# A change to a kernel

A Trainium2 kernel in raw Bass. Each change is traced through the code before it is run; then its result is given, and at the end why.

## The inputs

From the reference program:

~~~python
kernel_name = 'mk_xattn_ffn_d1_seqx_r4_3c2c3c'
~~~

The reference program's inputs, by name, type and shape:

~~~text
x: float32 [16, 256, 256]
ctx_1024: float32 [16, 256, 256]
L0_xattn_ifgate_w: float32 [16, 768]
L0_xattn_ifgate_b: float32 [16]
L0_xattn_outnorm_w: float32 [256]
L0_ffn_w1_w: float32 [1024, 256]
L0_ffn_w1_s: float32 [1024]
L0_ffn_w2_w: float32 [1024, 256]
L0_ffn_w2_s: float32 [1024]
L0_ffn_h1_w: float32 [1024, 1024]
L0_ffn_h1_s: float32 [1024]
L0_ffn_h2_w: float32 [1024, 1024]
L0_ffn_h2_s: float32 [1024]
L0_ffn_w3_w: float32 [256, 1024]
L0_ffn_w3_s: float32 [256]
~~~

## The kernel

This version passes the check below. Parts that the changes do not touch are left out, as marked.

~~~python
from contextlib import ExitStack
import numpy as np
import concourse.bass as bass
from concourse import mybir
ALU = mybir.AluOpType
ACT = mybir.ActivationFunctionType
AX = mybir.AxisListType
F32 = mybir.dt.float32
F32R = mybir.dt.float32r
BF16 = mybir.dt.bfloat16
I32 = mybir.dt.int32
P = 128
BATCH, SEQ, DIM = 16, 256, 256
HEADS, DH = 8, 32
HID = 1024
TILES = SEQ // P
CH = DIM // P
KH = HID // P
ROWGRP = P // DH
DV = DH + 1
STRIP = 32
STRIPS = P // STRIP
CAP = 15.0
# ... lines 24 to 27 left out
W = 2
PAIRS = BATCH // W
NT = W * SEQ
Q = W * TILES
BH = W * HEADS
UNIT = 1024
# ... lines 34 to 38 left out
UNITS = UNIT_W3 + KH * DIM // UNIT
COLS = UNITS * UNIT
LOADS = ((0, 2), (0, 2), (1, 2), (1, 2), (1, 1), (1, 3), (2, 4), (2, 4), (3, 2))
LAYERS = 4
GELU = 4
STAGE = 4
RAW = 4
# ... lines 46 to 54 stand in the diff
MIX_STEPS = 8 + RSQRT_STEPS + 1
GATE_STEPS = 3
SCAN_STEPS = 6
# ... lines 58 to 61 left out
def build(nc, x, x_t, ctx_tok, ctx_t, gate_w, gate_b, outnorm_w, w_cols, scales, w3_s, out):
    with ExitStack() as stack:
        def sb(name, shape, dt=F32):
            return stack.enter_context(nc.sbuf_tensor(name, shape, dt))
        def sem(name):
# ... lines 67 to 79 stand in the diff
        work = sb("work", [P, GELU, NT])
        xs = [sb(f"xs{n}", [P, Q, DIM]) for n in range(2)]
        z = sb("z", [P, Q, DIM])
        zT_buf = sb("zT", [P, CH, NT])
        ctxT_buf = sb("ctxT", [P, CH, NT])
        v_aug = sb("v_aug", [P, Q, HEADS, DV])
        rows = sb("rows", [ROWS, SEQ])
        state = sb("state", [P, W * HEADS * DV])
        num = sb("num", [P, Q * HEADS * DV])
        cols = sb("cols", [P, TILES, ROWS])
        e_cols = sb("e_cols", [P, TILES, 2, BH])
        floor = sb("floor", [P, W, TILES, HEADS])
# ... lines 92 to 98 stand in the diff
        ident_half = num[:, 672:672 + P // 2].bitcast(BF16)
        future_half = num[:, 736:736 + P // 2].bitcast(BF16)
        gw_plain = w3s_b[:].rearrange("p (c g) -> p c g", g=2 * ROW_FLOOR)
        gain_b = sb("gain_b", [P, DIM])
# ... lines 103 to 109 stand in the diff
        stats = sb("stats", [P, Q, 6])
        mv = sb("mv", [P, Q, 2])
        minus_mean = sb("minus_mean", [P, Q])
        moments = sb("moments", [P, 2, Q])
        nw = sb("nw", [P, 4, Q])
        rms = sb("rms", [P, 4, Q * HEADS])
        den = sb("den", [P, 2, Q * HEADS])
        inexact = sb("inexact", [P, UNITS])
        inexact_sum = sb("inexact_sum", [P, 1])
        general = sb("general", [1, 1], I32)
        ones = sb("ones", [P, 1])
        ps_f = stack.enter_context(nc.psum_tensor("ps_f", [P, 4, NT], F32))
        ps_a = stack.enter_context(nc.psum_tensor("ps_a", [P, 4, NT], F32))
# ... lines 123 to 128 left out
        s_gain = sem("s_gain")
        s_gw = sem("s_gw")
        s_gw_plain = sem("s_gw_plain")
# ... lines 132 to 138 stand in the diff
        s_square = sem("s_square")
        s_gained = sem("s_gained")
        s_floored = sem("s_floored")
# ... lines 142 to 173 left out
        s_ctxT = [sem(f"s_ctxT{n}") for n in range(2)]
# ... lines 175 to 179 left out
        s_xT = sem("s_xT")
        s_xT_centred = sem("s_xT_centred")
# ... lines 182 to 194 stand in the diff
        s_mall = [sem(f"s_mall{n}") for n in range(W)]
        s_colT = sem("s_colT")
# ... lines 197 to 225 left out
        s_mm = sem("s_mm")
# ... lines 227 to 236 left out
        def first(j):
            return isinstance(j, int) and j == 0
        def zT(j):
            return work[:, 0:CH] if first(j) else zT_buf[:]
        def ctxT(j):
            return work[:, CH:2 * CH] if first(j) else ctxT_buf[:]
        def moment_spread(k):
            per_token = z[:].rearrange("p q d -> p (q d)").rearrange("p (k t q) -> p k q t", k=2, q=Q)[:, k]
            return per_token.rearrange("p (o q) t -> p o q t", o=1).to_broadcast([P, CH, Q, P])
        def by_tile(a):
# ... lines 247 to 257 stand in the diff
        mixed = z[:].rearrange("p q d -> p (q d)")
        keys_part = zT_buf[0:GATE_COLS, 0, 0:SEQ]
        CENTRED = (2, 3)
        def gate_of(j):
            return ps_a[:, 3, 0:SEQ] if isinstance(j, int) and j == 1 else gate_out
        def x1_first(q):
            return ps_f[:, q, 0:DIM]
# ... lines 265 to 278 left out
        def reuse(eng, semaphore, value):
            if not (isinstance(value, int) and value <= 0):
                eng.wait_ge(semaphore, value)
        def score_tiles(b):
            return decay[:, b * HEADS * SEQ:(b + 1) * HEADS * SEQ].rearrange("p (c r n) -> p c r n", c=CH, r=ROWGRP)
        def decay_of(b, h, t):
            at = ((b * HEADS + h) * TILES + t) * P
# ... lines 286 to 288 left out
        def weights_in(eng, layer):
            eng.wait_ge(s_wgt[layer], 16 * sum(n == layer for n, _ in LOADS))
# ... lines 291 to 306 left out
        def _(sp):
            def load_z(j):
                if j > W:
                    sp.wait_ge(s_zTe, j)
                else:
                    sp.wait_ge(s_zT, j)
# ... lines 313 to 320 left out
            def load_xT(j):
                sp.wait_ge(s_farmm, j)
                sp.dma_start(zT(j), x_t[j]).then_inc(s_xT, 16)
            def load_ctxT(j):
                reuse(sp, s_qk, W * j if j > 1 else 0)
                sp.dma_start(ctxT(j), ctx_t[j]).then_inc(s_ctxT[j % 2], 16)
            def load_v(j):
                reuse(sp, s_pv, Q * j)
                reuse(sp, s_kwt, j)
                sp.dma_start(v_aug[:], ctx_tok[j]).then_inc(s_v, 16)
# ... lines 331 to 336 stand in the diff
                    reuse(sp, s_mall[b], 16 * (j - 1))
                sp.dma_start(m_rows, m_row).then_inc(s_mst, 16)
            def spread_max(j):
# ... lines 340 to 345 left out
                for b in range(W):
                    part = slice(b * HEADS, (b + 1) * HEADS)
# ... lines 348 to 364 left out
            def load_raw(n):
                if n < RAW:
                    sp.wait_ge(s_mix, MIX_STEPS * (PAIRS - 1))
# ... lines 368 to 371 left out
            sp.dma_start(gw_in, gate_w).then_inc(s_gw, 16)
# ... lines 373 to 377 left out
            sp.dma_start(gain_b[:], outnorm_w.to_broadcast([P, DIM])).then_inc(s_gain, 16)
# ... lines 379 to 381 left out
            sp.wait_ge(s_gate, 2)
            sp.dma_start(w3s_b[:], w3_s.to_broadcast([P, DIM])).then_inc(s_w3s, 16)
            load_v(1)
            keep_x1(0)
            for i in range(PAIRS):
                j, g = i + 1, i + 2
                if j < PAIRS and j > 1:
                    load_x(j)
                if g < PAIRS:
                    load_z(g)
                    load_ctxT(g)
# ... lines 393 to 398 stand in the diff
                    keep_rows(g)
                    spread_max(g)
                if i == PAIRS - 2:
                    for n in range(COMPARED_BEFORE_LAST + RAW):
                        load_raw(n)
                if i == PAIRS - 1:
# ... lines 405 to 412 left out
            sp.wait_ge(s_x1kept, 16 * PAIRS)
            sp.wait_ge(s_out, 16 * PAIRS)
            def general_path(i):
# ... lines 416 to 419 left out
                for q, u in enumerate(ORDER):
# ... lines 421 to 424 left out
                    else:
                        sp.wait_ge(s_mm, 2 * KH * g + q - 2 * STAGE + 1)
# ... lines 427 to 436 left out
        def _(pool):
            pool.memset(gb_in[:], 0.0).then_inc(s_gb0, 1)
            def load_weights(loads):
                for n in loads:
                    layer, units = LOADS[n]
                    start = sum(u for _, u in LOADS[:n]) * UNIT
                    part = slice(start, start + units * UNIT)
                    pool.dma_start(wgt[:, part], w_cols[:, part]).then_inc(s_wgt[layer], 16)
            def place_gate_weights():
                pool.wait_ge(s_gw, 16)
                pool.wait_ge(s_gw_plain, 1)
                dst = gw_plain.rearrange("p c (k e) -> p c k e", k=2)[:, :, :, HEADS:2 * HEADS]
# ... lines 449 to 469 stand in the diff
                reuse(pool, s_z2T, j)
                for b in range(W):
# ... lines 472 to 474 left out
            def first_gain():
# ... lines 476 to 478 left out
                for q, ready in enumerate((s_near_first, s_num_first, s_near, s_num)):
# ... lines 480 to 495 left out
            pool.affine_select(out=head_mask[:], in_=head_mask[:], compare_op=ALU.is_ge, fill=0.0, base=0,
                               pattern=[[0, CH], [-DH, ROWGRP], [0, DV]], channel_multiplier=1).then_inc(s_ident, 1)
            pool.wait_ge(s_ident, 7)
            pool.affine_select(out=head_mask[:], in_=head_mask[:], compare_op=ALU.is_ge, fill=0.0, base=DH - 1,
# ... lines 500 to 502 left out
            pool.tensor_copy(ident_half, ident[:]).then_inc(s_half_const, 1)
            pool.tensor_copy(future_half, future[:]).then_inc(s_half_const, 1)
# ... lines 505 to 511 stand in the diff
            load_weights((5, 6, 7, 8))
            for j in range(1, PAIRS):
                weigh_keys(j)
            def general_path(i):
                pool.sem_inc(s_alone, 1)
# ... lines 517 to 528 stand in the diff
                    act.wait_ge(s_zT_first, 1)
                    act.activation(zT(j)[:, 0], source[:, 0], ACT.Copy).then_inc(s_zTe_first, 1)
# ... lines 531 to 554 stand in the diff
                if j >= 2:
                    act.wait_ge(s_num, j)
                if j == 1:
                    act.wait_ge(s_num, 1)
                act.activation(f_row, rows[ROW_FLOOR:GATE_COLS], ACT.Exp, scale=-CAP).then_inc(s_gact, 1)
                act.wait_ge(s_gact, GATE_STEPS * j + 2)
                act.activation(f_row, f_row, ACT.Ln, bias=1.0).then_inc(s_gact, 1)
# ... lines 562 to 572 left out
            def decays(j, b):
                for n in range(CH * b, CH * (b + 1)):
                    act.wait_ge(s_mask, MASK_STEPS * j + n + 1)
                    part = decay[:, n * ROWGRP * SEQ:(n + 1) * ROWGRP * SEQ]
                    act.activation(part, part, ACT.Exp, scale=-1.0).then_inc(s_exp, 1)
            def first_decays(c):
                act.wait_ge(s_mask, 2 * c + 2)
                part = decay[:, c * ROWGRP * SEQ:(c + 1) * ROWGRP * SEQ]
                act.activation(part, part, ACT.Exp, scale=-1.0).then_inc(s_exp, 1)
            def masked_decays(bank):
                act.wait_ge(s_spread, HEADS // 2 + bank + 1)
                for h in (2 * bank, 2 * bank + 1):
                    for t in range(TILES):
                        row = ROW_G + HEADS + h
                        last = act.activation(decay_of(1, h, t), spread_out(h)[:, t * P:(t + 1) * P], ACT.Exp,
                                              scale=-1.0, bias=cols[:, t, row:row + 1])
                if bank % 2:
                    last.then_inc(s_exp, 1)
            def first_near(b, done):
                act.wait_ge(s_pv, TILES * (b + 1))
                near = value_out(0, b, 0)
                act.activation(num[:].rearrange("p (b t e) -> p b t e", b=W, t=TILES)[:, b, 0], near, ACT.Copy).then_inc(done, 1)
# ... lines 595 to 601 left out
            def take_near(j):
                dst = num[:].rearrange("p (b t e) -> p b t e", b=W, t=TILES)[:, :, 0]
                act.wait_ge(s_pv, Q * j + W)
                act.activation(dst, ps_a[:, 2:4, 0:HEADS * DV], ACT.Copy).then_inc(s_near, 1)
            def root(n, logs, v, y):
# ... lines 607 to 609 left out
                act.activation(y, logs, ACT.Exp, scale=-0.5).then_inc(s_root, 1)
            def keep_keys_part():
                act.wait_ge(s_keys_part, 1)
                act.activation(keys_part, gate_of(1)[0:GATE_COLS], ACT.Copy).then_inc(s_keys_kept, 1)
            def centre_first():
                act.wait_ge(s_mean, 1)
                for q in CENTRED:
                    act.activation(z2[:, q], x1_first(q), ACT.Identity, bias=minus_mean[:, q:q + 1]).then_inc(s_centred, 1)
            def scale_first():
                act.wait_ge(s_norm_root, 1)
                for n, q in enumerate(CENTRED):
                    act.wait_ge(s_centred, n + 1)
                    act.activation(z2[:, q], z2[:, q], ACT.Copy, scale=nw[:, 3, q:q + 1]).then_inc(s_z2_scaled, 1)
            def take_z2T(j):
                if first(j):
                    act.wait_ge(s_z2T_first, 1)
                    act.activation(z2_hi[:, 0], ps_a[:, 0], ACT.Copy).then_inc(s_z2hi_first, 1)
                    act.wait_ge(s_z2T, 1)
                    act.activation(z2_hi[:, 1], ps_a[:, 1], ACT.Copy).then_inc(s_z2hi, 1)
                    return
                act.wait_ge(s_z2T, j + 1)
                act.activation(z2_hi, ps_a[:, 0:CH], ACT.Copy).then_inc(s_z2hi, 1)
            def silu(i, m):
                bank = (turn_of(i) + 2 * m) % 4
                act.wait_ge(s_a, KH * i + m + 1)
                act.activation(work[:, m % 2], ps_f[:, bank], ACT.Silu, scale=scl[:, 0, m:m + 1]).then_inc(s_silu, 1)
            def hi_1(i, m):
                act.wait_ge(s_hf, KH * i + m + 1)
                act.activation(h_hi[0][:, m], work[:, 2 + m % 2], ACT.Copy).then_inc(s_hi1, 1)
            def gelu(i, layer, m):
                n = 2 * KH * i + KH * layer + m
                act.wait_ge(s_mm, n + 1)
                if layer == 0 and m < GELU:
                    act.wait_ge(s_lo1, KH * i + KH)
                else:
                    act.wait_ge(s_lo, n - GELU + 1)
# ... lines 646 to 653 stand in the diff
                for m in range(KH):
                    silu(i, m)
                    if m >= 1:
# ... lines 657 to 662 left out
                    for b in range(W):
                        decays(j, b)
                for m in range(KH):
# ... lines 666 to 678 stand in the diff
                    if g_stage and m == 7:
                        take_cols(g)
                if a_stage:
                    take_z2T(j)
            act.dma_start(xs[0][:, TILES:Q], x[0][:, TILES:Q]).then_inc(s_x_first[1], 16)
            act.dma_start(ctxT(0), ctx_t[0]).then_inc(s_ctxT[0], 16)
# ... lines 685 to 695 left out
            first_decays(0)
            masked_decays(0)
# ... lines 698 to 704 stand in the diff
            take_zT(1)
            root(1, rms[:, 1, 0:Q * HEADS], rms[:, 0, 0:Q * HEADS], rms[:, 3, 0:Q * HEADS])
# ... lines 707 to 722 left out
        def _(dve):
            count = {}
            def link(chain, base, ins):
                count[chain] = count.get(chain, 0) + 1
                ins.then_inc(chain, 1)
                dve.wait_ge(chain, base + count[chain])
# ... lines 729 to 746 left out
            def first_norm_stats(src):
# ... lines 748 to 754 left out
                dve.tensor_scalar(nw[:, 0, 0:Q], mv[:, :, 1], LN_EPS, None, ALU.add).then_inc(s_var, 1)
            def first_norm_apply(root, src, dst, done):
                dve.wait_ge(s_root, root + 1)
                newton(nw, Q)
                for q in range(Q):
                    dve.tensor_scalar(dst[:, q], src[:, q], mv[:, q, 0:1], nw[:, 3, q:q + 1], ALU.subtract, ALU.mult).then_inc(done, 1)
                dve.wait_ge(done, Q)
            def norm_stats(chain, j, src):
                base = NORM_STEPS * j - NORM_STEPS
# ... lines 764 to 787 left out
            def norm_1_apply(j):
                if plain(j):
                    dve.wait_ge(s_zT, j)
                norm_apply(j, xs[j], z, s_z)
            def keep_moments(j):
                reuse(dve, s_moments_out, 16 * (j - W))
                dve.tensor_copy(moments[:, 0], mv[:, :, 0])
                dve.tensor_copy(moments[:, 1], nw[:, 3, 0:Q]).then_inc(s_moments, 1)
            def norm_in_place(j):
                dve.wait_ge(s_moments_in, 16 * (j - W) + 16)
                dve.wait_ge(s_xT, 16 * (j - W) + 16)
# ... lines 799 to 817 stand in the diff
                f = f_row
                dve.tensor_tensor_scan(f, f, f, 0.0, ALU.add, ALU.max).then_inc(s_scan, 1)
            def shift_g(j):
# ... lines 821 to 823 left out
                g = rows[ROW_G:ROW_G + BH]
                dve.scalar_tensor_tensor(g, g, CAP, f, ALU.mult, ALU.add).then_inc(s_scan, 1)
# ... lines 826 to 836 left out
            def offsets(j):
# ... lines 838 to 840 left out
                dve.tensor_tensor(rows[ROW_FLOOR:GATE_COLS], f, m, ALU.subtract).then_inc(s_scan, 1)
                dve.tensor_scalar(rows[ROW_CHUNK:ROWS, 0:P], g[:, 0:P], c, None, ALU.subtract).then_inc(s_scan, 1)
                dve.tensor_scalar(rows[ROW_CHUNK:ROWS, P:SEQ], m[:, P:SEQ], -1.0, c, ALU.mult, ALU.add).then_inc(s_scan, 1)
# ... lines 844 to 853 left out
            def masks(j):
                dve.wait_ge(s_cols, j + 1)
                for b in range(W):
                    dve.wait_ge(s_mall[b], 16 * j)
                    for c in range(CH):
                        for h in range(c * ROWGRP, (c + 1) * ROWGRP):
                            for t in range(TILES):
                                part = decay_of(b, h, t)
# ... lines 862 to 884 left out
            def take_far(j):
# ... lines 886 to 888 left out
                dve.tensor_tensor(far, ps_a[:, 0:W, 0:HEADS * DV].rearrange("p b (h d) -> p b h d", d=DV), u, ALU.mult)\
                   .then_inc(s_far, 1)
            def take_num(j):
                dve.wait_ge(s_far, j + 1)
                dve.wait_ge(s_pv, Q * j + Q)
                dst = num[:].rearrange("p (b t e) -> p b t e", b=W, t=TILES)[:, :, 1]
                dve.tensor_tensor(dst, ps_a[:, 2:4, 0:HEADS * DV], state[:].rearrange("p (b n) -> p b n", b=W), ALU.add)\
# ... lines 896 to 902 stand in the diff
                far = state[:].rearrange("p (b n) -> p b n", b=W)[:, b]
                dve.tensor_tensor(dst, value_out(0, b, 1), far, ALU.add).then_inc(s_num if b else s_num_first, 1)
                dve.wait_ge(s_num if b else s_num_first, 1)
            def first_reduce(t):
# ... lines 907 to 909 left out
                link(s_lead, 0, dve.tensor_reduce(sums, squares, AX.X, ALU.add))
            def first_residual():
                dve.wait_ge(s_zT, 2)
                for q in range(Q):
                    at = slice(q * HEADS, (q + 1) * HEADS)
# ... lines 915 to 918 left out
            def keep_first_x1(half):
                dve.wait_ge(s_mixed, Q)
                dve.wait_ge(s_x1, Q)
                at = slice(half * TILES, (half + 1) * TILES)
                dve.tensor_tensor(xs[0][:, at], z[:, at], xs[0][:, at], ALU.add).then_inc(s_resid, 1 + half)
            def first_norm_2_stats():
# ... lines 925 to 931 left out
                dve.tensor_scalar(nw[:, 0, 0:Q], mv[:, :, 1], LN_EPS, None, ALU.add).then_inc(s_var, 1)
                dve.tensor_scalar(minus_mean[:], mv[:, :, 0], -1.0, None, ALU.mult).then_inc(s_mean, 1)
            def first_norm_2_apply():
                dve.wait_ge(s_root, 3)
                newton(nw, Q, s_norm_root)
                for q in range(Q):
                    if q not in CENTRED:
                        dve.tensor_scalar(z2[:, q], x1_first(q), mv[:, q, 0:1], nw[:, 3, q:q + 1], ALU.subtract, ALU.mult).then_inc(s_z2_first, 1)
            def first_divide():
# ... lines 941 to 944 left out
                dve.scalar_tensor_tensor(den[:, 0], den[:, 0], BACKEND_EPS,
                                         floor[:].rearrange("p b t h -> p (b t h)"), ALU.add, ALU.max).then_inc(s_floored, 1)
                dve.wait_ge(s_floored, 1)
                link(s_lead, 0, dve.reciprocal(den[:, 1], den[:, 0]))
            def first_mix():
                link(s_lead, 0, dve.tensor_tensor(rms[:, 2], rms[:, 2], den[:, 1], ALU.mult))
                link(s_lead, 0, dve.scalar_tensor_tensor(rms[:, 2], rms[:, 2], 1.0 / DH, den[:, 1], ALU.mult, ALU.mult))
                dve.tensor_scalar(rms[:, 0], rms[:, 2], RMS_EPS, None, ALU.add).then_inc(s_var, 1)
# ... lines 953 to 955 left out
            def mix_divide(j):
                count[s_mix] = 0
                base = MIX_STEPS * (j - 1)
# ... lines 959 to 966 left out
            def mix_square(j):
                base = MIX_STEPS * (j - 1)
# ... lines 969 to 974 left out
            def mix_rsqrt(j):
                base = MIX_STEPS * (j - 1)
# ... lines 977 to 979 left out
            def residual(j):
# ... lines 981 to 991 left out
                dve.tensor_tensor(kept, h, kept, ALU.add).then_inc(s_resid, 1)
                dve.wait_ge(s_resid, n + 3)
            def take_z2T(j):
                if first(j):
                    dve.wait_ge(s_z2hi_first, 1)
                    dve.tensor_tensor(z2_lo[:, 0], ps_a[:, 0], z2_hi[:, 0].bitcast(F32), ALU.subtract).then_inc(s_z2lo_first, 1)
                    dve.wait_ge(s_z2hi, 1)
                    dve.tensor_tensor(z2_lo[:, 1], ps_a[:, 1], z2_hi[:, 1].bitcast(F32), ALU.subtract).then_inc(s_z2lo, 1)
                    return
                dve.wait_ge(s_z2hi, j + 1)
                dve.tensor_tensor(z2_lo, ps_a[:, 0:CH], z2_hi.bitcast(F32), ALU.subtract).then_inc(s_z2lo, 1)
# ... lines 1003 to 1011 left out
            def lo_1(i, m):
                dve.wait_ge(s_hi1, KH * i + m + 1)
                dve.tensor_tensor(h_lo[0][:, m], work[:, 2 + m % 2], h_hi[0][:, m].bitcast(F32), ALU.subtract).then_inc(s_lo1, 1)
            def lo(i, layer, m):
                dve.wait_ge(s_hi, 2 * KH * i + KH * layer + m + 1)
                dve.tensor_tensor(h_lo[1 - layer][:, m], work[:, m % GELU], h_hi[1 - layer][:, m].bitcast(F32),
                                  ALU.subtract).then_inc(s_lo, 1)
            def finish(i):
                kept = resident(i)[:].rearrange("p (b t) d -> p b (t d)", b=W)
                scale = w3s_b[:].rearrange("p (o d) -> p o d", o=1).to_broadcast([P, TILES, DIM])
                if first(i):
                    dve.wait_ge(s_w3s, 16)
                for b in range(W):
                    dve.wait_ge(s_ymm, Q * i + W * TILES - W + b + 1)
                    bank = (turn_of(i) + b) % 4
                    dve.tensor_tensor(y_tmp[:, b].rearrange("p (t d) -> p t d", t=TILES),
                                      ps_f[:, bank].rearrange("p (t d) -> p t d", t=TILES), scale, ALU.mult).then_inc(s_ysc, 1)
                if isinstance(i, int):
                    dve.wait_ge(s_x1kept, 16 * i + 16)
                for b in range(W):
                    dve.wait_ge(s_ysc, W * i + b + 1)
                    dve.tensor_tensor(kept[:, b], y_tmp[:, b], kept[:, b], ALU.add).then_inc(s_y, 1)
            def decide():
                dve.wait_ge(s_inexact_all, 1)
                dve.tensor_scalar(general[:], ps_a[0:1, 0, 0:1], 0.0, None, ALU.is_gt).then_inc(s_general, 1)
            def finish_last(i):
                for q in range(Q):
                    b, t = q // TILES, q % TILES
                    at, bank = slice(t * DIM, (t + 1) * DIM), (turn_of(i) + q) % 4
# ... lines 1041 to 1052 left out
                    dve.tensor_tensor(kept, y_tmp[:, b, at], kept, ALU.add).then_inc(s_y if t else s_tail_y, 1)
# ... lines 1054 to 1062 left out
            def sum_inexact():
                dve.wait_ge(s_inexact, UNITS)
                dve.tensor_reduce(inexact_sum[:], inexact[:], AX.X, ALU.add).then_inc(s_inexact_sum, 1)
            def batch(i, a_stage, g_stage, last=False):
# ... lines 1067 to 1078 left out
                for m in range(KH):
# ... lines 1080 to 1084 left out
                    if g_stage and m == 4:
# ... lines 1086 to 1090 left out
                        take_far(j)
                    if g_stage and m == 6:
# ... lines 1093 to 1101 stand in the diff
                if a_stage:
                    mix_square(j)
                    mix_rsqrt(j)
                    residual(j)
                    norm_2_stats(j, xs[j % 2])
                for m in range(KH):
                    lo(i, 1, m)
# ... lines 1109 to 1120 stand in the diff
                    elif a_stage and not g_stage and m >= KH - COMPARED_BEFORE_LAST:
                        compare(m - KH + COMPARED_BEFORE_LAST)
# ... lines 1123 to 1130 left out
            dve.memset(rows[:], 0.0).then_inc(s_cleared, 1)
            dve.memset(state[:, 0:2 * SEQ], 0.0).then_inc(s_cleared, 1)
# ... lines 1133 to 1135 left out
            dve.tensor_scalar(gb[:], gb_in[:], 1.0 / CAP, None, ALU.mult).then_inc(s_gb, 1)
# ... lines 1137 to 1176 left out
        def _(pe):
# ... lines 1178 to 1182 left out
            def turn_z(j):
# ... lines 1184 to 1188 left out
                turn(z, ps_a[:, 0:CH], s_zT)
            def turn_first(src, ready, half_done, done):
                for q in range(Q):
                    pe.wait_ge(ready, q + 1)
                    for c in range(CH):
                        last = pe.transpose(ps_a[:, c, q * P:(q + 1) * P], src[:, q, c * P:(c + 1) * P], ident[:])
                        if q == Q - 1:
# ... lines 1196 to 1203 stand in the diff
                for c in range(CH):
                    if first(j) and base == 0:
                        pe.wait_ge(s_zTe if c else s_zTe_first, 1)
                    for b in range(W):
                        at = slice(HEADS * (1 - b), HEADS * (1 - b) + GATE_COLS)
                        last = pe.matmul(to, gw_plain[:, base + c, at], source[:, c, b * SEQ:(b + 1) * SEQ],
                                         start=(base == CH and b == 0 and c == 0), stop=(base == 0 and b == W - 1 and c == CH - 1))
                return last
            def plain_gates_keys(j):
                pe.wait_ge(s_gw_plain, 3)
                pe.wait_ge(s_ctxT[j], 16)
                if j:
                    to = gate_of(1)[0:GATE_COLS]
                    for c in range(CH):
                        for b in range(W):
                            at = slice(HEADS * (1 - b), HEADS * (1 - b) + GATE_COLS)
# ... lines 1220 to 1224 left out
            def plain_gates_normed(j):
                if not first(j):
                    pe.wait_ge(s_zTe, j + 1)
                plain_gates(j, zT(j), 0).then_inc(s_gate, 1)
# ... lines 1229 to 1251 left out
            def spread_maxima(b, h0):
                for h in (h0, h0 + 1):
                    row = b * HEADS + h
                    last = pe.matmul(spread_out(h), ident[:, row:row + 1].to_broadcast([P, P]), state[:, SEQ:2 * SEQ],
                                     start=True, stop=b == 0)
                    if b:
                        later = future_half.rearrange("p (o n) -> p o n", o=1).to_broadcast([P, TILES, P])
                        last = pe.matmul(spread_out(h).rearrange("p (o n) -> p o n", o=TILES), ident_half, later,
# ... lines 1260 to 1283 stand in the diff
                for t in range(TILES):
                    last = pe.transpose(rows_out[:, t * ROWS:(t + 1) * ROWS], rows[:, t * P:(t + 1) * P], ident[0:ROWS, 0:ROWS])
                last.then_inc(s_colT, 1)
            def scores(j, b):
                if b == 0:
                    pe.wait_ge(s_zTe, j + 1)
                    pe.wait_ge(s_cols, j + 1)
                    reuse(pe, s_z2lo, j)
                    reuse(pe, s_num, j)
# ... lines 1293 to 1296 left out
                for t in range(TILES):
                    for c in range(CH):
                        for r in range(ROWGRP):
                            d = slice(r * DH, (r + 1) * DH)
                            col = (c * TILES + t) * P
                            at = slice((b * TILES + t) * P, (b * TILES + t + 1) * P)
                            last = pe.matmul(score_out(j, b, r)[:, col:col + P], ctxT(j)[d, c, at], zT(j)[d, c, at], start=True, stop=True)
                last.then_inc(s_qk, 1)
            def make_state(j):
                pe.wait_ge(s_kwt, j + 1)
                pe.wait_ge(s_smat, SMAT_STEPS * j + (ROWGRP if first(j) else SMAT_STEPS))
                for b in range(W):
                    for h in range(HEADS):
                        strip = slice(h % ROWGRP * DH, (h % ROWGRP + 1) * DH)
# ... lines 1311 to 1313 left out
            def values_of_head(j, b, h, t):
                for n in range(STRIPS):
                    strip = slice(n * STRIP, (n + 1) * STRIP)
# ... lines 1317 to 1319 left out
            def first_values(b, part):
                pe.wait_ge(s_smat, ROWGRP * b + 2 * part + 2)
                for r in FIRST_WEIGHED[2 * part:2 * part + 2]:
                    for h in (r, r + ROWGRP):
                        for t in range(TILES):
                            if (b, part) == (0, 1):
                                for n in range(W):
                                    strip = slice(n * P // W, (n + 1) * P // W)
# ... lines 1328 to 1338 left out
            def read_state(j):
                pe.wait_ge(s_state, j + 1)
                for b in range(W):
                    at = slice((b * TILES + 1) * P, (b * TILES + 2) * P)
# ... lines 1343 to 1354 left out
            def swiglu(i, m, as_is):
# ... lines 1356 to 1361 left out
                for half, base in enumerate((UNIT_W1, UNIT_W2)):
                    if as_is and m % per == 0:
                        pe.wait_ge(*unit_landed(i - PAIRS, base + m // per))
# ... lines 1365 to 1378 left out
            def hidden(i, layer, m, ks, as_is):
# ... lines 1380 to 1382 left out
                if ks[0] == 0:
                    if as_is:
                        pe.wait_ge(*unit_landed(i - PAIRS, unit))
# ... lines 1386 to 1398 left out
                if ks[-1] == KH - 1:
                    last.then_inc(s_mm, 1)
# ... lines 1401 to 1413 left out
            def count_inexact():
                pe.wait_ge(s_inexact_sum, 1)
                pe.matmul(ps_a[0:1, 0, 0:1], inexact_sum[:], ones[:], start=True, stop=True).then_inc(s_inexact_all, 1)
            def project(i, as_is, final):
                per = UNIT // DIM
                def part(b, t, ks):
# ... lines 1420 to 1422 left out
                    for k in ks:
                        if as_is and k % per == 0:
                            pe.wait_ge(*unit_landed(i - PAIRS, UNIT_W3 + k // per))
                        pe.wait_ge(s_lo, 2 * KH * i + KH + max(k + 1, 5 + n))
                        w = columns(UNIT_W3 + k // per, k % per * DIM, DIM, as_is)
                        to = ps_f[:, bank, col:col + DIM]
# ... lines 1429 to 1569 left out
    for k, r0 in enumerate((ROW_G, ROW_FLOOR)):
# ... lines 1571 to 1583 left out
~~~

## The check

Each version is built for the chip and then run in the instruction-level simulator with its race detector on. The run must end, and the outputs must be finite and agree with the reference within bounds. A version can fail by a data race, a semaphore race, a deadlock, NaN or inf, wrong values, a read of memory that it has not written, or a refusal by the build. The simulator fills memory that was never written with NaN and refuses most reads of bytes that still belong to an earlier tile.

## Change 1, to the kernel above

~~~diff
--- before.py
+++ after.py
@@ -46,9 +46,6 @@
 ROW_G, ROW_FLOOR, ROW_CHUNK = 0, 32, 64
 ROWS = ROW_CHUNK + BH
 GATE_COLS = ROW_FLOOR + BH
-ROW_LOW = 64
-SPLIT_COLS = ROW_LOW + GATE_COLS
-SPLIT_WIDTH = SPLIT_COLS + HEADS
 COMPARED_BEFORE_LAST = 6
 RSQRT_STEPS = 11
 NORM_STEPS = 3 + RSQRT_STEPS
@@ -67,13 +64,12 @@
             return stack.enter_context(nc.semaphore(name))
         x1_kept = nc.dram_tensor("x1_kept", [PAIRS, P, Q, DIM], F32, kind="Internal").ap()
         m_rows = nc.dram_tensor("m_rows", [BH, SEQ], F32, kind="Internal").ap()
+        gate_rows = nc.dram_tensor("gate_rows", [P, P], F32, kind="Internal").ap()
         moment_rows = nc.dram_tensor("moment_rows", [2, P, Q], F32, kind="Internal").ap()
         wgt = sb("wgt", [P, COLS], F32R)
         h_hi = [sb(f"h_hi{n}", [P, KH, NT], F32R) for n in range(2)]
         h_lo = [sb(f"h_lo{n}", [P, KH, NT], F32R) for n in range(2)]
         z2_hi, z2_lo = h_hi[1][:, 0:CH], h_lo[1][:, 0:CH]
-        keys_hi, keys_lo = h_hi[0][:, 4:4 + CH], h_lo[0][:, 4:4 + CH]
-        normed_hi, normed_lo = h_hi[0][:, 6:6 + CH], h_lo[0][:, 6:6 + CH]
         decay = sb("decay", [P, BH * SEQ])
         stage = decay
         h_sq = decay[:, 0:Q * DIM]
@@ -92,7 +88,6 @@
         k_wt = num[:, 0:W * HEADS * DH].rearrange("p (b h d) -> p b h d", b=W, d=DH)
         heads = num[:].rearrange("p (n e) -> p n e", e=DV)
         gw_in = num[:, 512:512 + 3 * CH * 2 * HEADS].rearrange("p (c g) -> p c g", g=2 * HEADS)
-        gw = num[:, 608:608 + 2 * CH * 2 * HEADS].rearrange("p (c g) -> p c g", g=2 * HEADS)
         z2 = num[:, 0:Q * DIM].rearrange("p (q d) -> p q d", q=Q)
         y_tmp = num[:, 0:Q * DIM].rearrange("p (b n) -> p b n", b=W)
         w3s_b = sb("w3s_b", [P, DIM])
@@ -103,7 +98,8 @@
         ident = sb("ident", [P, P])
         future = sb("future", [P, P])
         head_mask = sb("head_mask", [P, CH, ROWGRP, DV])
-        gw_split = sb("gw_split", [P, 2 * CH, SPLIT_WIDTH], F32R)
+        gw = sb("gw", [P, 2 * CH, STRIP])
+        gates_in = sb("gates_in", [GATE_COLS, SEQ])
         scl = sb("scl", [P, 4, KH])
         gb_in = sb("gb_in", [GATE_COLS, 1])
         gb = sb("gb", [GATE_COLS, 1])
@@ -132,7 +128,6 @@
         s_spread = sem("s_spread")
         s_gw_clear = sem("s_gw_clear")
         s_gw_whole = sem("s_gw_whole")
-        s_gw_split = sem("s_gw_split")
         s_lead = sem("s_lead")
         s_x_first = [sem(f"s_x_first{n}") for n in range(W)]
         s_half_const = sem("s_half_const")
@@ -182,13 +177,11 @@
         s_z = sem("s_z")
         s_zT = sem("s_zT")
         s_zTe = sem("s_zTe")
-        s_keys_hi = sem("s_keys_hi")
-        s_keys_lo = sem("s_keys_lo")
-        s_zhi = sem("s_zhi")
-        s_zlo = sem("s_zlo")
         s_gate = sem("s_gate")
-        s_gate_low = sem("s_gate_low")
-        s_gate_sum = sem("s_gate_sum")
+        s_gate_strips = sem("s_gate_strips")
+        s_gate_out = sem("s_gate_out")
+        s_gate_in = sem("s_gate_in")
+        s_gates_clear = sem("s_gates_clear")
         s_gact = sem("s_gact")
         s_scan = sem("s_scan")
         s_mst = sem("s_mst")
@@ -247,11 +240,11 @@
             return a.rearrange("p c (q t) -> p c q t", q=Q)
         def plain(j):
             return j < W
-        gate_low = decay[0:GATE_COLS, Q * DIM:Q * DIM + SEQ]
-        gate_sum = decay[0:GATE_COLS, Q * DIM + SEQ:Q * DIM + 2 * SEQ]
+        gate_strips = decay[:, Q * DIM:Q * DIM + P]
         f_row = state[0:BH, 0:SEQ]
         m_row = state[0:BH, SEQ:2 * SEQ]
         gate_out = ps_a[:, 2, 0:SEQ]
+        strips_out = ps_a[:, 2, 0:P]
         rows_out = ps_a[:, 2, SEQ:SEQ + TILES * ROWS]
         FIRST_WEIGHED = (2, 3, 0, 1)
         gained = work[:, CH:2 * CH].rearrange("p c n -> p (c n)")
@@ -331,6 +324,21 @@
             def load_x(j):
                 reuse(sp, s_out, 16 * (j - 1))
                 sp.dma_start(xs[j % 2][:], x[j]).then_inc(s_xin[j % 2], 16)
+            def sort_gates(j):
+                sp.wait_ge(s_gate_strips, j - W + 1)
+                reuse(sp, s_gate_in, 16 * W * 2 * (j - W))
+                sp.dma_start(gate_rows, gate_strips).then_inc(s_gate_out, 16)
+                sp.wait_ge(s_gate_out, 16 * (j - W) + 16)
+                if j == W:
+                    sp.wait_ge(s_gates_clear, 1)
+                else:
+                    sp.wait_ge(s_gact, GATE_STEPS * (j - 1) + 1)
+                by_head = gate_rows.rearrange("(b t y) n -> b y t n", b=W, t=TILES)
+                for k, r0 in enumerate((ROW_G, ROW_FLOOR)):
+                    for b in range(W):
+                        at = slice(r0 + b * HEADS, r0 + (b + 1) * HEADS)
+                        sp.dma_start(gates_in[at].rearrange("h (t n) -> h t n", t=TILES), by_head[b, k * HEADS:(k + 1) * HEADS])\
+                          .then_inc(s_gate_in, 16)
             def keep_rows(j):
                 sp.wait_ge(s_scan, SCAN_STEPS * j + 3)
                 for b in range(W):
@@ -393,6 +401,7 @@
                     spread_moments(g)
                     load_xT(g)
                     load_v(g)
+                    sort_gates(g)
                 if j < PAIRS:
                     keep_x1(j)
                 if g < PAIRS:
@@ -449,21 +458,12 @@
                 src = gw_in.rearrange("p c (k g) -> p c k g", k=2)
                 pool.tensor_copy(dst[:, 0:CH], src[:, 0:CH]).then_inc(s_gw_plain, 1)
                 pool.tensor_tensor(dst[:, CH:2 * CH], src[:, CH:2 * CH], src[:, 2 * CH:3 * CH], ALU.add).then_inc(s_gw_plain, 1)
-            def split_gate_weights():
-                pool.memset(gw_split[:].bitcast(F32), 0.0).then_inc(s_gw_clear, 1)
-                pool.tensor_copy(gw[:, 0:CH], gw_in[:, 0:CH]).then_inc(s_gw_whole, 1)
-                pool.tensor_tensor(gw[:, CH:2 * CH], gw_in[:, CH:2 * CH], gw_in[:, 2 * CH:3 * CH], ALU.add).then_inc(s_gw_whole, 1)
-                pool.wait_ge(s_gw_whole, 2)
+            def place_sorted_gate_weights():
+                pool.memset(gw[:], 0.0).then_inc(s_gw_clear, 1)
+                pool.memset(gates_in[:], 0.0).then_inc(s_gates_clear, 1)
                 pool.wait_ge(s_gw_clear, 1)
-                for k, r0 in enumerate((ROW_G, ROW_FLOOR)):
-                    at = slice(HEADS + r0, 2 * HEADS + r0)
-                    pool.tensor_copy(gw_split[:, :, at], gw[:, :, k * HEADS:(k + 1) * HEADS]).then_inc(s_gw_split, 1)
-                pool.wait_ge(s_gw_split, 2)
-                for k, r0 in enumerate((ROW_G, ROW_FLOOR)):
-                    at = slice(HEADS + r0, 2 * HEADS + r0)
-                    low = slice(ROW_LOW + HEADS + r0, ROW_LOW + 2 * HEADS + r0)
-                    pool.tensor_tensor(gw_split[:, :, low], gw[:, :, k * HEADS:(k + 1) * HEADS], gw_split[:, :, at].bitcast(F32),
-                                       ALU.subtract).then_inc(s_gw_split, 1)
+                pool.tensor_copy(gw[:, 0:CH, 0:2 * HEADS], gw_in[:, 0:CH]).then_inc(s_gw_whole, 1)
+                pool.tensor_tensor(gw[:, CH:2 * CH, 0:2 * HEADS], gw_in[:, CH:2 * CH], gw_in[:, 2 * CH:3 * CH], ALU.add).then_inc(s_gw_whole, 1)
             def weigh_keys(j):
                 pool.wait_ge(s_ecols, j + 1)
                 pool.wait_ge(s_v, 16 * j + 16)
@@ -505,7 +505,7 @@
             load_weights((0, 1, 2, 3))
             weigh_keys(0)
             load_weights((4,))
-            split_gate_weights()
+            place_sorted_gate_weights()
             pool.wait_ge(s_gain, 16)
             pool.tensor_scalar(gain_b[:], gain_b[:], 1.0, None, ALU.add).then_inc(s_gain, 1)
             first_gain()
@@ -517,12 +517,6 @@
             if_general(pool, general_path)
         @block.scalar
         def _(act):
-            def split_keys(j):
-                act.wait_ge(s_ctxT[j % 2], 16 * (j // 2) + 16)
-                reuse(act, s_gate, j)
-                if j >= 2:
-                    act.wait_ge(s_mm, 2 * KH * (j - 2) + KH)
-                act.activation(keys_hi, ctxT(j), ACT.Copy).then_inc(s_keys_hi, 1)
             def take_zT(j):
                 source = ps_a[:, 0:CH]
                 if first(j):
@@ -531,24 +525,17 @@
                     act.wait_ge(s_zT, 1)
                     act.activation(zT(j)[:, 1], source[:, 1], ACT.Copy).then_inc(s_zTe, 1)
                     return
-                if plain(j):
-                    act.wait_ge(s_zT, j + 1)
-                    act.activation(zT(j), source, ACT.Copy).then_inc(s_zTe, 1)
-                    return
-                act.wait_ge(s_zTe, j + 1)
-                reuse(act, s_gate, j)
-                if j >= 2:
-                    act.wait_ge(s_mm, 2 * KH * (j - 2) + KH)
-                act.activation(normed_hi, zT(j), ACT.Copy).then_inc(s_zhi, 1)
-            def take_gate_low(j):
+                act.wait_ge(s_zT, j + 1)
+                act.activation(zT(j), source, ACT.Copy).then_inc(s_zTe, 1)
+            def take_gate_strips(j):
                 act.wait_ge(s_gate, j + 1)
-                act.activation(gate_low, gate_out[ROW_LOW:SPLIT_COLS], ACT.Copy).then_inc(s_gate_low, 1)
+                act.activation(gate_strips, strips_out, ACT.Copy).then_inc(s_gate_strips, 1)
             def soft_cap(j):
                 if plain(j):
                     act.wait_ge(s_gate, j + 1)
                 else:
-                    act.wait_ge(s_gate_sum, j - W + 1)
-                act.activation(rows[0:GATE_COLS], gate_of(j)[0:GATE_COLS] if plain(j) else gate_sum, ACT.Tanh, bias=gb[:], scale=1.0 / CAP).then_inc(s_gact, 1)
+                    act.wait_ge(s_gate_in, 16 * W * 2 * (j - W + 1))
+                act.activation(rows[0:GATE_COLS], gate_of(j)[0:GATE_COLS] if plain(j) else gates_in[:], ACT.Tanh, bias=gb[:], scale=1.0 / CAP).then_inc(s_gact, 1)
             def softplus(j):
                 act.preload_act_table_set("natural_log_exp_and_others")
                 act.wait_ge(s_gact, GATE_STEPS * j + 1)
@@ -646,8 +633,6 @@
                 act.activation(work[:, m % GELU], ps_f[:, (turn_of(i) + m) % 4], ACT.Gelu,
                                scale=scl[:, 2 + layer, m:m + 1]).then_inc(s_gelu, 1)
                 act.wait_ge(s_gelu, n + 1)
-                if layer == 1 and m == 4 and isinstance(i, int) and i + 2 < PAIRS:
-                    act.wait_ge(s_gate, i + 3)
                 act.activation(h_hi[1 - layer][:, m], work[:, m % GELU], ACT.Copy).then_inc(s_hi, 1)
             def batch(i, a_stage, g_stage):
                 j, g = i + 1, i + 2
@@ -666,13 +651,10 @@
                     gelu(i, 0, m)
                     if a_stage and m == 5:
                         take_near(j)
-                if g_stage:
-                    split_keys(g)
-                    take_zT(g)
                 for m in range(KH):
                     gelu(i, 1, m)
                     if g_stage and m == 2:
-                        take_gate_low(g)
+                        take_gate_strips(g)
                     if g_stage and m == 3:
                         soft_cap(g)
                         softplus(g)
@@ -698,7 +680,7 @@
             first_decays(1)
             for bank in range(1, HEADS // 2):
                 masked_decays(bank)
-            act.wait_ge(s_gw_split, 4)
+            act.wait_ge(s_gw_whole, 2)
             first_near(0, s_near_first)
             first_near(1, s_near)
             first_num_square()
@@ -799,19 +781,10 @@
                 dve.tensor_tensor(by_tile(zT(j)), by_tile(zT(j)), moment_spread(0), ALU.subtract).then_inc(s_xT_centred, 1)
                 dve.wait_ge(s_xT_centred, j - W + 1)
                 dve.tensor_tensor(by_tile(zT(j)), by_tile(zT(j)), moment_spread(1), ALU.mult).then_inc(s_zTe, 1)
-            def split_keys_low(j):
-                dve.wait_ge(s_keys_hi, j - W + 1)
-                dve.tensor_tensor(keys_lo, ctxT(j), keys_hi.bitcast(F32), ALU.subtract).then_inc(s_keys_lo, 1)
-            def split_normed_low(j):
-                dve.wait_ge(s_zhi, j - W + 1)
-                dve.tensor_tensor(normed_lo, zT(j), normed_hi.bitcast(F32), ALU.subtract).then_inc(s_zlo, 1)
             def norm_2_stats(j, src):
                 norm_stats(s_norm2, j, src)
             def norm_2_apply(j, src):
                 norm_apply(j, src, z2, s_z2)
-            def add_gate_low(j):
-                dve.wait_ge(s_gate_low, j - W + 1)
-                dve.tensor_tensor(gate_sum, gate_out[0:GATE_COLS], gate_low, ALU.add).then_inc(s_gate_sum, 1)
             def scan_f(j):
                 dve.wait_ge(s_gact, GATE_STEPS * j + GATE_STEPS)
                 n = SCAN_STEPS * j
@@ -896,7 +869,7 @@
                    .then_inc(s_num, 1)
             def first_num(b):
                 if b == 0:
-                    dve.wait_ge(s_gw_split, 4)
+                    dve.wait_ge(s_gw_whole, 2)
                 dve.wait_ge(s_far, 1)
                 dve.wait_ge(s_pv, TILES * (b + 1))
                 dst = num[:].rearrange("p (b t e) -> p b t e", b=W, t=TILES)[:, b, 1]
@@ -1093,9 +1066,6 @@
                         norm_in_place(g)
                     if a_stage and m == 7:
                         take_num(j)
-                        if g_stage:
-                            split_keys_low(g)
-                            split_normed_low(g)
                         mix_divide(j)
                     if last:
                         compare(COMPARED_BEFORE_LAST + m)
@@ -1109,12 +1079,10 @@
                     if a_stage and m == 1:
                         norm_rsqrt(s_norm2, j)
                         norm_2_apply(j, xs[j % 2])
-                    if g_stage and m == 2:
-                        add_gate_low(g)
-                    if g_stage and m == 3:
+                    if g_stage and m == 1:
                         scan_f(g)
                         shift_g(g)
-                    if g_stage and m == 4:
+                    if g_stage and m == 2:
                         scan_m(g)
                     if last:
                         compare(COMPARED_BEFORE_LAST + KH + m)
@@ -1196,8 +1164,6 @@
                             last.then_inc(done if c else half_done, 1)
             def turn_z2(j):
                 pe.wait_ge(s_z2, j)
-                if isinstance(j, int) and 0 < j < PAIRS - 1:
-                    pe.wait_ge(s_zhi, j)
                 turn(z2, ps_a[:, 0:CH], s_z2T)
             def plain_gates(j, source, base):
                 to = gate_of(j)[0:GATE_COLS]
@@ -1260,24 +1226,16 @@
                                          start=False, stop=True)
                 last.then_inc(s_spread, 1)
             def gates(j):
-                pe.wait_ge(s_gw_split, 4)
-                pe.wait_ge(s_keys_lo, j - W + 1)
+                pe.wait_ge(s_gw_whole, 2)
+                pe.wait_ge(s_ctxT[j % 2], 16 * (j // 2) + 16)
                 pe.wait_ge(s_zTe, j + 1)
                 pe.wait_ge(s_num, j)
-                to = gate_out[0:SPLIT_COLS]
-                for b in range(W):
-                    at = slice(HEADS * (1 - b), HEADS * (1 - b) + SPLIT_COLS)
+                for base, source in ((CH, ctxT(j)), (0, zT(j))):
                     for c in range(CH):
-                        for part in (keys_hi, keys_lo):
-                            pe.matmul(to, gw_split[:, CH + c, at], part[:, c, b * SEQ:(b + 1) * SEQ],
-                                      start=(b == 0 and c == 0 and part is keys_hi), stop=False)
-                pe.wait_ge(s_zlo, j - W + 1)
-                for b in range(W):
-                    at = slice(HEADS * (1 - b), HEADS * (1 - b) + SPLIT_COLS)
-                    for c in range(CH):
-                        for part in (normed_hi, normed_lo):
-                            last = pe.matmul(to, gw_split[:, c, at], part[:, c, b * SEQ:(b + 1) * SEQ], start=False,
-                                             stop=(b == W - 1 and c == CH - 1 and part is normed_lo))
+                        for n in range(STRIPS):
+                            strip = slice(n * STRIP, (n + 1) * STRIP)
+                            last = pe.matmul(strips_out[strip], gw[:, base + c], source[:, c, n * P:(n + 1) * P],
+                                             start=(base == CH and c == 0), stop=(base == 0 and c == CH - 1))
                 last.then_inc(s_gate, 1)
             def turn_rows(j):
                 pe.wait_ge(s_scan, SCAN_STEPS * j + SCAN_STEPS)
~~~

### Trace

1. Hunks in diff order.
 - Split constants go.
 - DRAM `gate_rows` [128,128] appears, and the `keys_*`/`normed_*` views of `h_hi[0]`, `h_lo[0]` chunks 4..7 go.
 - `gw` moves out of `num[:,608:]` into its own [P,4,32] F32 tensor. `gates_in` [48,256] appears, and `gw_split` goes.
 - Seven semaphores go; `s_gate_strips`, `s_gate_out`, `s_gate_in`, `s_gates_clear` come.
 - `gate_strips` is `decay[:,1024:1152]`; `strips_out` is `ps_a[:,2,0:128]`.
 - SP gets `sort_gates(g)` after `load_v(g)`.
 - Pool: `place_sorted_gate_weights` replaces the split.
 - ACT: `split_keys` and the later `take_zT` go, `take_gate_strips` comes, `soft_cap` reads `gates_in`, and the `s_gate` wait in `gelu` goes.
 - DVE: the low parts go, and `scan_f`/`shift_g` move to m==1, `scan_m` to m==2.
 - PE: `turn_z2` loses `s_zhi`, and `gates` is rewritten.

2. Layout. For n=0..3, `strips_out[strip]` takes `gw[:, base + c]` (K=128, M=32) times `source[:, c, n*P:(n+1)*P]` (N=128). Columns of `source` run b, t, token, so strip n is (b=n//2, t=n%2). `gate_rows` row n*32+y is split `(b t y)` with y=32, and `by_head[b, k*8:(k+1)*8]` is [8,2,128]. It lands in `gates_in` rows r0+8b..r0+8b+8. The removed windows began at `HEADS*(1-b)` over gates at column 8+r0, giving row r0+8b as well. The values agree: b=1, k=1 goes to rows 40..47 in both.

3. Weights. Columns 0..15 of `gw` are k*8+h, and 16..31 are zero by memset. Context chunks CH.. get `gw_in` chunk CH plus chunk 2CH, as before. The copies follow `pool.wait_ge(s_gw_clear, 1)`. `s_gw_whole` reaches 2 only when both are complete, and PE waits for 2. All operands are F32 in SBUF, so Pool stays off PSUM.

4. Accumulation. Each strip has `start` at base==CH, c==0, then three matmuls without it, `stop` at the last. Four starts share bank 2. The Trainium skill's PSUM page states that `first_mm` clears the bank only on the 32-partition quadrants written, so strip 1's start leaves strip 0's sums alone. The four strips are column tiles over the same full rows, not row tiles, so the row-tile collision does not arise. `rows_out` in bank 2 is rewritten later by `turn_rows`.

5. Is bank 2 free when `gates(g)` begins? The last readers are `take_num(j)` on DVE and `take_near(j)` on ACT. `pe.wait_ge(s_num, j)` with argument g means j+1, so `take_num(j)` is done. The removed `s_keys_lo` wait also implied `take_near(j)`, which ACT issues after `gelu(i,0,5)`. Does `s_num` imply it? `take_num` stands at m==7 of the first lo loop. If `lo(i,0,7)` precedes it there, DVE has waited for `s_hi` of gelu 7, which ACT does after `take_near` on its strict FIFO. The call of `lo` in that loop is in lines left out (1080 to 1084), as is the place of `gates` on PE. The second loop prints `lo` first, so the order is likely but not printed.

6. PE inputs. g=2: `s_ctxT[0]` must reach 16*1+16=32, made by context 0 and context 2. g=7: `s_ctxT[1]` must reach 64, fourth load. `s_zTe` ≥ g+1 comes from `norm_in_place`. Overwriting: `load_ctxT` waits for `s_qk` of later scores on PE, and `load_xT` for `s_farmm`. PE matmuls complete in order, so both cover the gate reads.

7. `gate_strips` in `decay`, now on all 128 partitions. Before the write, `s_num` implies pair j's values have read `decay`. `h_sq` ends at column 1024, so it does not overlap. The next writer is `spread_max(g)` on SP, behind `s_mst`, scans, rows, `soft_cap`, `s_gate_in`, and SP's own wait for `s_gate_out`. The store has therefore finished reading. Raw staging begins only after `s_mix` of the last pair, when no gate stage runs.

8. SP values. g=2: strips ≥1, no reuse wait, store, `s_gate_out` ≥16, `s_gates_clear` ≥1, then four loads give 64; ACT waits 16*2*2*1=64. g=3: reuse 64, out ≥32, `s_gact` ≥7 (`soft_cap(2)` complete), in becomes 128. g=7: reuse 320, out 96, `s_gact` ≥19, in 384. The skill's DMA page warns against a shared semaphore with partial counts. Here each round starts only after the former full count and each wait is for the full total, so no wait is met by mixed increments. Rows 16..31 of `gates_in` are memset before the first load, and reach ACT through SP.

9. `num` now has no `gw`. Both first writers over `gw_in` (512..607), `first_near` and `first_num`, wait for `s_gw_whole` 2, after the last Pool reads. The wait is earlier than before, but nothing later reads `gw_in` in the printed Pool code.

10. Deadlock. DVE at m==1 blocks in `scan_f(g)` for `s_gact` 3g+3, having done lo(1,0) and lo(1,1). ACT must first do gelu(1,2), strips, gelu(1,3). gelu(1,3) has n=16i+11 and waits `s_lo` ≥16i+8, all layer 0. `norm_2_apply` precedes `scan_f`, so `turn_z2` on PE is fed. After softplus, gelu(1,4) needs lo(1,0), gelu(1,5) lo(1,1). `scan_m` follows lo(1,2), whose hi is already made. SP needs `s_pv`, `s_kwt`, `s_farmm`, all from earlier work, before `sort_gates`. `keep_x1(j)` now waits behind it, but `finish(i)` asks only for x1kept of i. No cycle shows.

11. Removed waits. `gelu`'s `s_gate` wait guarded the `keys_hi` and `normed_hi` views in `h_hi[0]` chunks 4..7, which no longer live there. `turn_z2`'s `s_zhi`: it writes banks 0 and 1 after `s_z2`, behind `take_far` and the mixing on DVE. The former ACT read there is `take_z2T` of the previous pair, before this batch. Nothing printed needs it.

12. Space. `gw_split` was 4*120*4=1920 bytes; new tensors take 512+1024=1536. Semaphores fall by three.

13. Weighing: layout, counts, DRAM order and cycle checks close. The riskiest new access is `gates(g)` writing bank 2 against `take_near(j)`, closed by `pe.wait_ge(s_num, j)` through `lo(i,0,7)`, partly on unseen lines. The forecast is a pass, with a race as the remaining risk.

Verdict before the run: it passes the check (chance of passing: 80 in 100).

### Result

The version passed the check. It also gave the right result on a Trainium2 chip.

## Why change 1 passed

A near version read memory that it had not written, or went out of bounds:

~~~text
RuntimeError: Attempt to read data for sbuf tensor gates_in (id: 31) accessed memory that's partially uninitialized
~~~

From that version to this one:

~~~diff
--- before.py
+++ after.py
@@ -182,4 +182,5 @@
         s_gate_out = sem("s_gate_out")
         s_gate_in = sem("s_gate_in")
+        s_gates_clear = sem("s_gates_clear")
         s_gact = sem("s_gact")
         s_scan = sem("s_scan")
@@ -329,5 +330,8 @@
                 sp.dma_start(gate_rows, gate_strips).then_inc(s_gate_out, 16)
                 sp.wait_ge(s_gate_out, 16 * (j - W) + 16)
-                reuse(sp, s_gact, GATE_STEPS * (j - 1) + 1 if j > W else 0)
+                if j == W:
+                    sp.wait_ge(s_gates_clear, 1)
+                else:
+                    sp.wait_ge(s_gact, GATE_STEPS * (j - 1) + 1)
                 by_head = gate_rows.rearrange("(b t y) n -> b y t n", b=W, t=TILES)
                 for k, r0 in enumerate((ROW_G, ROW_FLOOR)):
@@ -457,4 +461,5 @@
             def place_sorted_gate_weights():
                 pool.memset(gw[:], 0.0).then_inc(s_gw_clear, 1)
+                pool.memset(gates_in[:], 0.0).then_inc(s_gates_clear, 1)
                 pool.wait_ge(s_gw_clear, 1)
                 pool.tensor_copy(gw[:, 0:CH, 0:2 * HEADS], gw_in[:, 0:CH]).then_inc(s_gw_whole, 1)
~~~

`soft_cap` reads `gates_in[:]`, all 48 rows of [GATE_COLS, SEQ]. The four loads of `sort_gates` write only `slice(r0 + b * HEADS, r0 + (b + 1) * HEADS)`: rows 0..15 for ROW_G and 32..47 for ROW_FLOOR. Rows 16..31 get no gate, so something else must write them.

In this version `pool.memset(gates_in[:], 0.0).then_inc(s_gates_clear, 1)` writes them. At j == W, `sp.wait_ge(s_gates_clear, 1)` holds the first loads until the memset is complete. ACT waits for `s_gate_in` ≥ 64, which those four loads make, so it reads after both. Later rounds never touch rows 16..31, so the zeros stay.

The near version has neither the memset nor its semaphore, and its `reuse(..., 0)` waits for nothing at j == W. Its message names `gates_in` as "partially uninitialized". The reading instruction is not named; the printed reader is the Tanh in `soft_cap`. The deciding rule, that an operand like this one, read by ACT's Tanh, must be written in full before it is read, comes from the check and the message. A memset without the wait would still leave an indirect order before the loads: the copies that raise `s_gw_whole` follow the memset on Pool, `gates` waits for `s_gw_whole` ≥ 2, and SP waits for the strips made from its result. Whether the check accepts that order was not run.

The trace in hindsight. The forecast was right. Step 8 decided it: it stated that rows 16..31 are memset before the first load and that the memset reaches ACT through SP. It did not spell out that the loads skip those rows, and step 13 ranked the bank 2 access above this one.

Recounted: `s_gate_in` 64, 128 and 384, `s_gact` 7 and 19, space 1920 against 1536 bytes.

Step 5, and step 13 after it, rested on left-out lines for `lo` in the first loop and for the place of `gates`. Step 10 rested partly on left-out calls. The pass shows no race or deadlock in the simulator, and the chip's right result agrees, though one right result does not prove that order.

To carry over. When a tensor filled by partial loads replaces one written whole, list the rows the loads write against the rows the reader takes. Check that the gap is cleared, and that the clear is ordered before the first load and the first read.
